# A change to a kernel

A Trainium2 kernel in Tile. Each change is traced through the code before it is run; then its result is given, and at the end why.

## The inputs

From the reference program:

~~~python
kernel_name = 'mk_conv_preact_d4_conv_nchw128_4a3cc7'
~~~

The reference program's inputs, by name, type and shape:

~~~text
x: float32 [8, 128, 64, 64]
L0_conv_conv_w: float32 [64, 64, 3, 3]
L0_conv_conv_b: float32 [64]
L0_conv_expand_w: float32 [64, 128]
L0_conv_concat_w: float32 [128, 64]
L0_conv_concat_b: float32 [64]
L0_conv_ln_g: float32 [64]
L0_conv_ln_b: float32 [64]
L0_conv_in_w: float32 [64, 256]
L0_conv_in_b: float32 [256]
L0_conv_conv1d_w: float32 [3, 128]
L0_conv_conv1d_b: float32 [128]
L0_conv_xproj_w: float32 [128, 36]
L0_conv_dt_w: float32 [4, 128]
L0_conv_dt_b: float32 [128]
L0_conv_A_log: float32 [128, 16]
L0_conv_D_ssm: float32 [128]
L0_conv_out_w: float32 [128, 64]
L0_conv_out_b: float32 [64]
L1_conv_w_down: float32 [128, 128, 9]
L1_conv_w_up: float32 [128, 128, 9]
L1_conv_w_right: float32 [128, 128, 9]
L1_conv_w_left: float32 [128, 128, 9]
L2_conv_w1: float32 [128, 128, 5, 1]
L2_conv_w3: float32 [128, 1, 3, 1]
L2_conv_w4: float32 [128, 3, 1, 8]
L3_conv_offset_w: float32 [27, 128, 3, 3]
L3_conv_offset_b: float32 [27]
L3_conv_dcn_w: float32 [128, 128, 3, 3]
L3_conv_dcn_b: float32 [128]
L3_conv_gamma: float32 [128]
L3_conv_beta: float32 [128]
~~~

## The kernel

This version passes the check below. Parts that the changes do not touch are left out, as marked.

~~~python
from contextlib import ExitStack
import numpy as np
import concourse.bass as bass
import concourse.tile as tile
from concourse import mybir
from concourse._compat import with_exitstack
from concourse.masks import make_identity
F32 = mybir.dt.float32
I32 = mybir.dt.int32
AF = mybir.ActivationFunctionType
ALU = mybir.AluOpType
PSUM = bass.MemoryType.PSUM
DRAM = bass.MemoryType.DRAM
P = 128
B, C, H, W = 8, 128, 64, 64
HW = H * W
NB2 = B // 2
GC, D, DI, N, R, KC = 64, 64, 128, 16, 4, 3
T = 512
TR = T // W
NCH = HW // T
KK = 9
SIDE = H + 3
NT = HW // P
@with_exitstack
def conv_preact_kernel(ctx: ExitStack, tc: tile.TileContext, a: dict, out: bass.AP):
    nc = tc.nc
# ... lines 28 to 34 stand in the diff
    make_identity(nc, ident)
    gmat = const.tile([P, P], F32, name="gmat")
    nc.gpsimd.memset(gmat, 0.25)
    gview = gmat.rearrange("p (g q) -> p g q", q=4)
    nc.gpsimd.affine_select(
        out=gview, in_=gview, pattern=[[-4, 32], [0, 4]], compare_op=ALU.is_ge,
        fill=0.0, base=0, channel_multiplier=1,
    )
    nc.gpsimd.affine_select(
        out=gview, in_=gview, pattern=[[4, 32], [0, 4]], compare_op=ALU.is_ge,
        fill=0.0, base=3, channel_multiplier=-1,
# ... lines 46 to 54 stand in the diff
    def group_stats(src, psum, tag):
        st = small.tile([P, 8, 6], F32, name="gn_st")
        for i in range(8):
            nc.vector.bn_stats(st[:, i, :], src[:, i * 512 : (i + 1) * 512])
        mv = small.tile([P, 2], F32, name="gn_mv")
        nc.vector.bn_aggr(mv, st.rearrange("p a s -> p (a s)"))
        ps = psum.tile([P, 512], F32, tag=tag, name="gn_ps")
        nc.tensor.matmul(ps[:, 0:1], lhsT=gmat, rhs=mv[:, 0:1], start=True, stop=True)
        gm = small.tile([P, 1], F32, name="gn_mean")
        nc.vector.tensor_copy(gm, ps[:, 0:1])
        dm = small.tile([P, 1], F32, name="gn_dm")
        nc.vector.tensor_sub(dm, mv[:, 0:1], gm)
        vv = small.tile([P, 1], F32, name="gn_vv")
        nc.vector.scalar_tensor_tensor(vv, dm, dm, mv[:, 1:2], ALU.mult, ALU.add)
        nc.tensor.matmul(ps[:, 1:2], lhsT=gmat, rhs=vv, start=True, stop=True)
        sd = small.tile([P, 1], F32, name="gn_sd")
        nc.scalar.activation(sd, ps[:, 1:2], AF.Sqrt, bias=eps)
        rs = small.tile([P, 1], F32, name="gn_rs")
        nc.vector.reciprocal(rs, sd)
# ... lines 74 to 249 stand in the diff
    with ExitStack() as ctx:
        wp = ctx.enter_context(tc.tile_pool(name="l1w", bufs=1))
        pp = ctx.enter_context(tc.tile_pool(name="l1ps", bufs=2, space=PSUM))
        for name in ("w_down", "w_up", "w_right", "w_left"):
            w = wp.tile([P, K, P], F32, name=name)
            nc.sync.dma_start(w, a[name])
            if name in ("w_down", "w_up"):
                views = [v.rearrange("p b (h w) -> p b h w", w=W) for v in X]
            else:
                views = [v.rearrange("p b (h w) -> p b w h", w=W) for v in X]
            reverse = name in ("w_up", "w_left")
            for s in range(1, H):
                cur = H - 1 - s if reverse else s
                prev = cur + 1 if reverse else cur - 1
                for i, v in enumerate(views):
                    ps = pp.tile([P, NB2, W], F32, tag=f"ps{i}", name=f"ps{i}")
                    for k in [PAD] + [k for k in range(K) if k != PAD]:
                        c0, c1 = max(0, PAD - k), min(W, W + PAD - k)
                        nc.tensor.matmul(
                            ps[:, :, c0:c1],
                            lhsT=w[:, k, :],
                            rhs=v[:, :, prev, c0 + k - PAD : c1 + k - PAD],
                            start=(k == PAD),
                            stop=(k == K - 1),
                        )
                    nc.vector.scalar_tensor_tensor(
                        v[:, :, cur, :], ps, 0.0, v[:, :, cur, :], ALU.max, ALU.add
                    )
def layer2_and_samples(tc, a, ident, slot, x1d, x3d, tables, group_stats, rows):
    nc = tc.nc
    with ExitStack() as ctx:
        wp = ctx.enter_context(tc.tile_pool(name="l2w", bufs=1))
        w2 = ctx.enter_context(tc.tile_pool(name="l2", bufs=2))
        pp = ctx.enter_context(tc.tile_pool(name="l2ps", bufs=4, space=PSUM))
        po = ctx.enter_context(tc.tile_pool(name="l2om", bufs=1, space=PSUM))
        w1 = wp.tile([P, 5, P], F32, name="w1")
        nc.sync.dma_start(w1, a["w1"])
        w3 = wp.tile([P, 3], F32, name="w3")
        nc.sync.dma_start(w3, a["w3"])
        w4s = wp.tile([P, 3, 8], F32, name="w4s")
        nc.sync.dma_start(w4s, a["w4"])
        w4 = wp.tile([P, 3, P], F32, name="w4")
        for k in range(3):
            nc.vector.tensor_copy(
                w4[:, k, :].rearrange("p (i g) -> p i g", g=8),
                w4s[:, k, :].unsqueeze(1).to_broadcast([P, 16, 8]),
            )
        offw = wp.tile([P, KK, 3 * KK], F32, name="offw")
        nc.sync.dma_start(offw, a["offset_w"])
        offb = wp.tile([3 * KK, 1], F32, name="offb")
        nc.sync.dma_start(offb, a["offset_b"])
        base_i = wp.tile([P, NT, 3, 3, 2], I32, name="base_i")
        for half in range(2):
            sl = slice(half * 64, half * 64 + 64)
            nc.gpsimd.iota(
                base_i[sl, :, :, :, 0], pattern=[[2, NT], [1, 3], [0, 3]],
                base=half - 1, channel_multiplier=0,
            )
            nc.gpsimd.iota(
                base_i[sl, :, :, :, 1], pattern=[[0, NT], [0, 3], [1, 3]],
                base=-1, channel_multiplier=1,
            )
        base = wp.tile([P, NT, 2 * KK], F32, name="base")
        nc.vector.tensor_copy(base, base_i.rearrange("p t i j c -> p t (i j c)"))
        zero = wp.tile([SIDE, 2, C], F32, name="zero")
        nc.gpsimd.memset(zero, 0.0)
        for b in range(B):
            tab = tables[b].rearrange("(y x) (q c) -> x y q c", x=SIDE, c=C)
            for q in range(4):
                gone = []
                for d in (q // 2, q % 2):
                    gone.append([(0, 2 - d), (2 - d + H, SIDE)])
                for y0, y1 in gone[0]:
                    nc.sync.dma_start(tab[:, y0:y1, q, :], zero[:, 0 : y1 - y0, :])
                yv = slice(2 - q // 2, 2 - q // 2 + H)
                for x0, x1 in gone[1]:
                    nc.sync.dma_start(
                        tab[x0:x1, yv, q, :].rearrange("x y c -> y x c"),
                        zero[0:H, 0 : x1 - x0, :],
                    )
        t1 = wp.tile([P, H + 2, W], F32, name="t1")
        nc.gpsimd.memset(t1, 0.0)
        for b in range(B):
            xb = slot(b)
            x3b = rows(xb)
            for q in range(NCH):
                s = slice(q * T, q * T + T)
                x1 = w2.tile([P, T], F32, name="x1")
                nc.sync.dma_start(x1, x1d[b][:, s])
                nc.gpsimd.tensor_add(xb[:, s], xb[:, s], x1)
            gm, rs = group_stats(xb, pp, "ps")
            xf = w2.tile([P, HW], F32, tag="xn", name="xn2", bufs=1)
            nc.vector.tensor_scalar(xf, xb, gm, rs, ALU.subtract, ALU.mult)
            xn = rows(xf)
            for g in range(NCH):
                r0 = g * TR
                ps = pp.tile([P, TR, W], F32, tag="ps", name="ps_t1")
                for k in (2, 0, 1, 3, 4):
                    o0, o1 = max(0, 2 - k - r0), min(TR, H + 2 - k - r0)
# ... lines 349 to 357 left out
            for g in range(NCH):
                r0 = g * TR
# ... lines 360 to 366 left out
                ps = pp.tile([P, TR, W], F32, tag="ps", name="ps_t4")
                for k in (1, 0, 2):
                    dx = 2 * (k - 1)
                    c0, c1 = max(0, -dx), min(W, W - dx)
# ... lines 371 to 378 left out
                xg = x3b[:, r0 : r0 + TR, :]
                nc.gpsimd.tensor_add(xg, xg, t3)
            nc.sync.dma_start(x3d[b], xb)
            gm, rs = group_stats(xb, pp, "ps")
            xf = w2.tile([P, HW], F32, tag="xn", name="xn3", bufs=1)
            nc.vector.tensor_scalar(xf, xb, gm, rs, ALU.subtract, ALU.mult)
            xn = rows(xf)
            tab = tables[b].rearrange("(y x) (q c) -> x y q c", x=SIDE, c=C)
            for t0 in range(0, NT, 4):
                ps = pp.tile([P, 4, P], F32, tag="ps", name="ps_tok")
# ... lines 389 to 393 left out
                for q in range(4):
                    dy, dx = q // 2, q % 2
# ... lines 396 to 403 left out
            for g in range(NCH):
                r0 = g * TR
                ps = pp.tile([P, TR, W], F32, tag="ps", name="ps_off")[0 : 3 * KK]
                for k in [4] + [k for k in range(KK) if k != 4]:
                    dy, dx = k // 3 - 1, k % 3 - 1
                    o0, o1 = max(0, -(r0 + dy)), min(TR, H - r0 - dy)
                    c0, c1 = max(0, -dx), min(W, W - dx)
# ... lines 411 to 450 left out
            mask = w2.tile([P, NT, KK], F32, name="mask", bufs=1)
# ... lines 452 to 462 left out
def layer3(tc, a, ident, eps, slot, x3d, tables, y_out):
    nc = tc.nc
    PAIR = 2
    G3, WT = 3, 8
    with ExitStack() as ctx:
        wp = ctx.enter_context(tc.tile_pool(name="l3w", bufs=1))
# ... lines 469 to 474 left out
        st = wp.tile([P, B * NCH, 6], F32, name="bn_st")
        with tc.tile_pool(name="l3m", bufs=1) as mp, tc.tile_pool(name="l3", bufs=2) as w2, tc.tile_pool(
            name="l3ps", bufs=2, space=PSUM
        ) as pp, tc.tile_pool(name="l3pr", bufs=1, space=PSUM) as pr_pool:
# ... lines 479 to 488 left out
            def sample(b, t, k0, wps, samp, col):
                idx, _ = views[b]
                got = w2.tile([P, G3, 4, C], F32, name="got", bufs=7)
                for k in range(G3):
                    nc.gpsimd.indirect_dma_start(
# ... lines 494 to 496 left out
                        in_offset=bass.IndirectOffsetOnAxis(ap=idx[:, t, k0 + k : k0 + k + 1], axis=0),
                    )
                prod = pr_pool.tile([P, 2, T], F32, name="prod")
                prod = prod[:, :, 0 : G3 * C].rearrange("p q (k c) -> p k q c", c=C)
                def weights(q0):
                    w = wps[:, t % WT, k0 : k0 + G3, q0 : q0 + 2]
                    return w.unsqueeze(3).to_broadcast([P, G3, 2, C])
# ... lines 504 to 507 left out
                ps = pp.tile([P, G3, P], F32, name="ps_s")
                for k in range(G3):
                    for q in range(2):
                        nc.tensor.matmul(
                            ps[:, k, :], lhsT=got[:, k, q, :], rhs=ident, start=(q == 0), stop=(q == 1)
                        )
                nc.scalar.copy(samp[:, k0 : k0 + G3, col : col + P], ps)
            def convolve(b, t0, samp):
                ps = pp.tile([P, PAIR * P], F32, name="ps_o")
                for k in range(KK):
                    nc.tensor.matmul(
                        ps, lhsT=dcn_w[:, k, :], rhs=samp[:, k, :], start=(k == 0), stop=(k == KK - 1)
                    )
                nc.scalar.activation(
                    slot(b)[:, t0 * P : (t0 + PAIR) * P], ps, AF.Identity, bias=dcn_b
                )
            with tc.manual_schedule():
# ... lines 525 to 527 left out
                for b in range(B):
                    _, wgt = views[b]
                    for t0 in range(0, NT, PAIR):
                        if t0 == NT // 2 and b + 1 < B:
                            begin(b + 1)
                        if t0 % WT == 0:
                            wps = pp.tile([P, WT, KK, 4], F32, name="wps")
                            nc.scalar.copy(wps, wgt[:, t0 : t0 + WT, :, :])
                        samp = w2.tile([P, KK, PAIR * P], F32, name="samp")
                        for j in range(PAIR):
                            for k0 in range(0, KK, G3):
                                sample(b, t0 + j, k0, wps, samp, j * P)
                                for work in later.pop(step, ()):
                                    work()
                                step += 1
                        later.setdefault(step + 1, []).append(
                            lambda b=b, t0=t0, samp=samp: convolve(b, t0, samp)
                        )
                        if (t0 + PAIR) * P % T == 0:
                            g = (t0 + PAIR) * P // T - 1
                            later.setdefault(step + 4, []).append(
                                lambda b=b, g=g: nc.vector.bn_stats(
                                    st[:, b * NCH + g, :], slot(b)[:, g * T : (g + 1) * T]
# ... lines 551 to 555 left out
        mv = wp.tile([P, 2], F32, name="bn_mv")
        nc.vector.bn_aggr(mv, st.rearrange("p a s -> p (a s)"))
        sc = wp.tile([P, 1], F32, name="bn_sc")
        nc.scalar.activation(sc, mv[:, 1:2], AF.Sqrt, bias=eps)
        nc.vector.reciprocal(sc, sc)
        nc.vector.tensor_mul(sc, sc, gamma)
        with tc.tile_pool(name="l3e", bufs=4) as ep:
            E = 2 * T
            for b in range(B):
                for g in range(HW // E):
                    s = slice(g * E, (g + 1) * E)
                    x3 = ep.tile([P, E], F32, name="x3")
                    nc.sync.dma_start(x3, x3d[b][:, s])
                    v = slot(b)[:, s]
                    nc.vector.tensor_scalar(v, v, mv[:, 0:1], sc, ALU.subtract, ALU.mult)
                    nc.scalar.activation(v, v, AF.Identity, bias=beta)
                    nc.vector.scalar_tensor_tensor(v, v, 0.1, v, ALU.mult, ALU.max)
                    nc.gpsimd.tensor_add(x3, x3, v)
                    nc.scalar.dma_start(y_out[b][:, s], x3)
def layouts(i):
    col = lambda v: v.reshape(-1, 1)
    return {
# ... lines 578 to 593 stand in the diff
        "D_ssm": col(i["L0_conv_D_ssm"]),
        "out_w": i["L0_conv_out_w"],
        "out_b": col(i["L0_conv_out_b"]),
        "w_down": i["L1_conv_w_down"].transpose(1, 2, 0),
        "w_up": i["L1_conv_w_up"].transpose(1, 2, 0),
        "w_right": i["L1_conv_w_right"].transpose(1, 2, 0),
        "w_left": i["L1_conv_w_left"].transpose(1, 2, 0),
        "w1": i["L2_conv_w1"].reshape(C, C, 5).transpose(1, 2, 0),
        "w3": i["L2_conv_w3"].reshape(C, 3),
        "w4": i["L2_conv_w4"].reshape(C, 3, 8),
        "offset_w": i["L3_conv_offset_w"].reshape(3 * KK, C, KK).transpose(1, 2, 0),
        "offset_b": col(i["L3_conv_offset_b"]),
        "dcn_w": i["L3_conv_dcn_w"].reshape(C, C, KK).transpose(1, 2, 0),
        "dcn_b": col(i["L3_conv_dcn_b"]),
        "gamma": col(i["L3_conv_gamma"]),
        "beta": col(i["L3_conv_beta"]),
    }
def kernel(**inputs):
    import concourse.bacc as _bacc
    from concourse.bass_utils import run_bass_kernel_spmd as _run
    nc = _bacc.Bacc("TRN2", target_bir_lowering=False, num_devices=1)
    arrays, args = {}, {}
    for name, v in layouts({k: np.asarray(v) for k, v in inputs.items()}).items():
        v = np.ascontiguousarray(v)
        arrays[f"in_{name}"] = v
        args[name] = nc.dram_tensor(f"in_{name}", v.shape, mybir.dt.from_np(v.dtype), kind="ExternalInput").ap()
    out = nc.dram_tensor("out", (B, C, H, W), F32, kind="ExternalOutput").ap()
# ... lines 621 to 623 left out
~~~

## The check

Each version is built for the chip and then run in the instruction-level simulator with its race detector on. The run must end, and the outputs must be finite and agree with the reference within bounds. A version can fail by a data race, a semaphore race, a deadlock, NaN or inf, wrong values, a read of memory that it has not written, or a refusal by the build. The simulator fills memory that was never written with NaN and refuses most reads of bytes that still belong to an earlier tile. Tile gives a tile its slot at its first write; tiles of one tag take their slots in the order in which the code first writes them, while other ready work may be reordered; a deadlock over slots is found when the kernel is built.

## Change 1, to the kernel above

~~~diff
--- before.py
+++ after.py
@@ -28,7 +28,6 @@
     x_in = a["x"].rearrange("b c h w -> b c (h w)")
     y_out = out.rearrange("b c h w -> b c (h w)")
     const = ctx.enter_context(tc.tile_pool(name="const", bufs=1))
-    big = ctx.enter_context(tc.tile_pool(name="big", bufs=1))
     small = ctx.enter_context(tc.tile_pool(name="small", bufs=2))
     dram = ctx.enter_context(tc.tile_pool(name="dram", bufs=1, space=DRAM))
     ident = const.tile([P, P], F32, name="ident")
@@ -46,9 +45,6 @@
     )
     eps = const.tile([P, 1], F32, name="eps")
     nc.gpsimd.memset(eps, 1e-5)
-    X = [big.tile([P, NB2, HW], F32, name=f"X{i}") for i in range(2)]
-    def slot(b):
-        return X[b // NB2][:, b % NB2, :]
     x1d = [dram.tile([C, HW], F32, name=f"x1d{b}") for b in range(B)]
     x3d = [dram.tile([C, HW], F32, name=f"x3d{b}") for b in range(B)]
     tables = [dram.tile([SIDE * SIDE, 4 * C], F32, name=f"table{b}") for b in range(B)]
@@ -74,176 +70,438 @@
         return gm, rs
     def rows(ap):
         return ap.rearrange("p (r w) -> p r w", w=W)
+    norm1 = const.tile([P, B, 2], F32, name="norm1")
+    layer0(tc, a, ident, gmat, x_in, x1d, norm1)
+    big = ctx.enter_context(tc.tile_pool(name="big", bufs=1))
+    X = [big.tile([P, NB2, HW], F32, name=f"X{i}") for i in range(2)]
+    def slot(b):
+        return X[b // NB2][:, b % NB2, :]
     for b in range(B):
-        nc.sync.dma_start(slot(b), x_in[b])
-    layer0(tc, a, slot, x1d, group_stats, rows)
+        nc.sync.dma_start(slot(b), x1d[b])
+        nc.vector.tensor_scalar(
+            slot(b), slot(b), norm1[:, b, 0:1], norm1[:, b, 1:2], ALU.subtract, ALU.mult
+        )
     layer1(tc, a, X)
     layer2_and_samples(tc, a, ident, slot, x1d, x3d, tables, group_stats, rows)
     layer3(tc, a, ident, eps, slot, x3d, tables, y_out)
-def layer0(tc, a, slot, x1d, group_stats, rows):
+def layer0(tc, a, ident, gmat, x_in, x1d, norm1):
     nc = tc.nc
+    CH = 2 * T
+    CR = CH // W
+    NCK = HW // CH
     with ExitStack() as ctx:
         wp = ctx.enter_context(tc.tile_pool(name="l0w", bufs=1))
         w2 = ctx.enter_context(tc.tile_pool(name="l0", bufs=2))
-        pb = ctx.enter_context(tc.tile_pool(name="l0bc", bufs=4, space=PSUM))
-        pm = ctx.enter_context(tc.tile_pool(name="l0ps", bufs=4, space=PSUM))
-        def load(name, shape, src):
+        pbc = ctx.enter_context(tc.tile_pool(name="l0bc", bufs=2, space=PSUM))
+        py = ctx.enter_context(tc.tile_pool(name="l0y", bufs=1, space=PSUM))
+        pcv = ctx.enter_context(tc.tile_pool(name="l0cv", bufs=2, space=PSUM))
+        pg = ctx.enter_context(tc.tile_pool(name="l0g", bufs=1, space=PSUM))
+        def load(name, shape, *parts):
             t = wp.tile(shape, F32, name=name)
-            nc.sync.dma_start(t, src)
+            for sl, src in parts:
+                nc.sync.dma_start(t[sl], src)
             return t
-        expand_w = load("expand_w", [D, 2 * D], a["expand_w"])
-        concat_w = load("concat_w", [2 * D, D], a["concat_w"])
-        in_w = load("in_w", [D, 2 * DI], a["in_w"])
-        xproj_w = load("xproj_w", [DI, R + 2 * N], a["xproj_w"])
-        dt_w = load("dt_w", [R, DI], a["dt_w"])
-        concat_b = load("concat_b", [D, 1], a["concat_b"])
-        ln_g = load("ln_g", [D, 1], a["ln_g"])
-        ln_b = load("ln_b", [D, 1], a["ln_b"])
-        in_b = load("in_b", [DI, 2], a["in_b"])
-        c1_w = load("c1_w", [DI, KC], a["conv1d_w"])
-        c1_b = load("c1_b", [DI, 1], a["conv1d_b"])
-        dt_b = load("dt_b", [DI, 1], a["dt_b"])
-        d_ssm = load("d_ssm", [DI, 1], a["D_ssm"])
-        a_neg = load("a_neg", [DI, N], a["A_log"])
-        nc.scalar.activation(a_neg, a_neg, AF.Exp)
-        nc.vector.tensor_scalar_mul(a_neg, a_neg, -1.0)
-        eps64 = wp.tile([D, 1], F32, name="eps64")
-        nc.gpsimd.memset(eps64, 1e-5)
-        conv = wp.tile([P, 9, P], F32, name="conv")
-        nc.gpsimd.memset(conv, 0.0)
-        nc.sync.dma_start(conv[GC:P, :, GC:P], a["conv_w"])
-        out_w = wp.tile([DI, P], F32, name="out_w")
-        nc.gpsimd.memset(out_w, 0.0)
-        nc.sync.dma_start(out_w[:, 0:D], a["out_w"])
-        eye = wp.tile([D, P], F32, name="eye")
-        nc.gpsimd.memset(eye, 1.0)
-        nc.gpsimd.affine_select(
-            out=eye, in_=eye, pattern=[[-1, P]], compare_op=ALU.is_equal,
-            fill=0.0, base=0, channel_multiplier=1,
-        )
-        bias = wp.tile([P, 1], F32, name="bias")
-        nc.sync.dma_start(bias[0:D, :], a["out_b"])
-        nc.sync.dma_start(bias[GC:P, :], a["conv_b"])
-        avg = wp.tile([D, D], F32, name="avg")
-        nc.gpsimd.memset(avg, 1.0 / D)
-        def product(lhsT, rhs, m=P):
-            ps = pm.tile([P, T], F32, tag="ps", name="ps")
-            nc.tensor.matmul(ps[0:m, :], lhsT=lhsT, rhs=rhs, start=True, stop=True)
-            return ps[0:m, :]
-        for b in range(B):
-            xb = slot(b)
-            gm, rs = group_stats(xb, pm, "ps")
-            xn_old = xs_old = carry_old = None
-            for g in range(NCH):
-                r0 = g * TR
-                xn = w2.tile([P, TR + 2, W], F32, name="xn")
-                if g:
-                    nc.gpsimd.tensor_copy(xn[:, 0, :], xn_old[:, TR, :])
-                n_rows = TR + (g < NCH - 1)
-                nc.vector.tensor_scalar(
-                    xn[:, 1 : 1 + n_rows, :], rows(xb)[:, r0 : r0 + n_rows, :], gm, rs,
-                    ALU.subtract, ALU.mult,
+        ALL, LO, HI = slice(0, P), slice(0, 64), slice(64, P)
+        both = lambda src: ((LO, src), (HI, src))
+        expand_t = load("expand_t", [P, D], (ALL, a["expand_t"]))
+        concat_w = load("concat_w", [P, D], (ALL, a["concat_w"]))
+        in_w = load("in_w", [P, 2 * DI], *both(a["in_w"]))
+        xproj_w = load("xproj_w", [DI, R + 2 * N], (ALL, a["xproj_w"]))
+        xdt_t = load("xdt_t", [R, DI], (slice(0, R), a["xdt_t"]))
+        dt_w = load("dt_w", [R, DI], (slice(0, R), a["dt_w"]))
+        concat_b = load("concat_b", [P, 1], *both(a["concat_b"]))
+        ln_g = load("ln_g", [P, 1], *both(a["ln_g"]))
+        ln_b = load("ln_b", [P, 1], *both(a["ln_b"]))
+        in_b = load("in_b", [DI, 2], (ALL, a["in_b"]))
+        c1_w = load("c1_w", [DI, KC], (ALL, a["conv1d_w"]))
+        c1_rows = load("c1_rows", [P, KC * DI], (ALL, a["conv1d_rows"].to_broadcast([P, KC * DI])))
+        c1_b = load("c1_b", [DI, 1], (ALL, a["conv1d_b"]))
+        dt_b = load("dt_b", [DI, 1], (ALL, a["dt_b"]))
+        d_ssm = load("d_ssm", [DI, 1], (ALL, a["D_ssm"]))
+        a_neg = load("a_neg", [DI, N], (ALL, a["A_log"]))
+        conv = load("conv", [P, 9, GC], (HI, a["conv_w"]))
+        out_w = load("out_w", [DI, D], (ALL, a["out_w"]))
+        out_b = load("out_b", [P, 1], *both(a["out_b"]))
+        bias = [
+            load("bias0", [P, 1], (HI, a["conv_b"])),
+            load("bias1", [P, 1], (LO, a["conv_b"])),
+        ]
+        with tc.manual_schedule():
+            nc.scalar.preload_act_table_set("natural_log_exp_and_others")
+            nc.vector.tensor_add(bias[0][LO], out_b[LO], concat_b[LO])
+            nc.vector.tensor_add(bias[1][HI], out_b[HI], concat_b[HI])
+            eps = wp.tile([P, 1], F32, name="eps0")
+            nc.gpsimd.memset(eps, 1e-5)
+            def ps_g(name):
+                return pg.tile([P, T], F32, tag="g", name=name)
+            avg = wp.tile([P, P], F32, name="avg")
+            nc.gpsimd.memset(avg, 0.0)
+            nc.gpsimd.memset(avg[LO, 0:D], 1.0 / D)
+            nc.gpsimd.memset(avg[HI, D:P], 1.0 / D)
+            ps = ps_g("ps_ec")
+            nc.tensor.matmul(ps[LO, 0:D], lhsT=expand_t, rhs=concat_w, start=True, stop=True)
+            ec = wp.tile([D, D], F32, name="ec")
+            nc.vector.tensor_copy(ec, ps[LO, 0:D])
+            row = wp.tile([D, 1], F32, name="row")
+            nc.vector.reduce_sum(row, ec, axis=mybir.AxisListType.X)
+            nc.vector.tensor_scalar_mul(row, row, -1.0 / D)
+            ecc = wp.tile([D, D], F32, name="ecc")
+            nc.vector.tensor_scalar_add(ecc, ec, row)
+            ps = ps_g("ps_cb")
+            nc.tensor.matmul(ps[:, 0:1], lhsT=avg, rhs=concat_b, start=True, stop=True)
+            cbc = wp.tile([P, 1], F32, name="cbc")
+            nc.vector.tensor_sub(cbc, concat_b, ps[:, 0:1])
+            ps = ps_g("ps_ib")
+            for i in range(2):
+                nc.tensor.matmul(
+                    ps[:, i : i + 1], lhsT=in_w[LO, i * DI : (i + 1) * DI], rhs=ln_b[LO], start=True, stop=True
                 )
-                mid = xn[:, 1 : 1 + TR, :].rearrange("p r w -> p (r w)")
-                ex = w2.tile([2 * D, T], F32, tag="tmp", name="ex", bufs=6)
-                nc.scalar.copy(ex, product(expand_w, mid[0:GC, :]))
-                t = w2.tile([D, T], F32, name="t")
-                nc.scalar.activation(t, product(concat_w, ex, D), AF.Identity, bias=concat_b)
-                tcen = w2.tile([D, T], F32, tag="tmp", name="tcen", bufs=6)
-                nc.vector.tensor_sub(tcen, t, product(avg, t, D))
-                sq = w2.tile([D, T], F32, tag="tmp", name="sq", bufs=6)
-                nc.gpsimd.tensor_mul(sq, tcen, tcen)
-                sd = w2.tile([D, T], F32, tag="tmp", name="sd", bufs=6)
-                nc.scalar.activation(sd, product(avg, sq, D), AF.Sqrt, bias=eps64)
-                nc.vector.reciprocal(sd, sd)
-                tn = w2.tile([D, T], F32, tag="tmp", name="tn", bufs=6)
-                nc.gpsimd.tensor_mul(tn, tcen, sd)
-                nc.gpsimd.tensor_scalar(tn, tn, ln_g, ln_b, ALU.mult, ALU.add)
-                xs = w2.tile([DI, KC - 1 + T], F32, name="xs")
-                if g:
-                    nc.gpsimd.tensor_copy(xs[:, 0 : KC - 1], xs_old[:, T : T + KC - 1])
-                else:
-                    nc.gpsimd.memset(xs[:, 0 : KC - 1], 0.0)
-                nc.scalar.activation(
-                    xs[:, KC - 1 :], product(in_w[:, 0:DI], tn), AF.Identity, bias=in_b[:, 0:1]
+            nc.vector.tensor_add(in_b, in_b, ps[:, 0:2])
+            nc.vector.tensor_scalar_mul(in_w, in_w, ln_g)
+            w_k = wp.tile([P, KC, DI], F32, name="w_k")
+            nc.vector.tensor_mul(
+                w_k, c1_rows.rearrange("p (k i) -> p k i", i=DI), in_w[:, 0:DI].unsqueeze(1).to_broadcast([P, KC, DI])
+            )
+            b_xc = wp.tile([DI, KC], F32, name="b_xc")
+            nc.vector.tensor_copy(b_xc[:, 0:1], c1_w[:, 2:3])
+            for i in (1, 2):
+                nc.vector.tensor_add(b_xc[:, i : i + 1], b_xc[:, i - 1 : i], c1_w[:, 2 - i : 3 - i])
+            nc.vector.tensor_scalar(b_xc, b_xc, in_b[:, 0:1], c1_b, ALU.mult, ALU.add)
+            ps = ps_g("ps_dt")
+            nc.tensor.matmul(ps[:, 0:DI], lhsT=xdt_t, rhs=dt_w, start=True, stop=True)
+            w_dt = wp.tile([DI, DI], F32, name="w_dt")
+            nc.vector.tensor_copy(w_dt, ps[:, 0:DI])
+            w_bc = wp.tile([DI, 2, 8, N], F32, name="w_bc")
+            for i in range(2):
+                nc.vector.tensor_copy(
+                    w_bc[:, i], xproj_w[:, R + i * N : R + (i + 1) * N].unsqueeze(1).to_broadcast([DI, 8, N])
                 )
-                zs = w2.tile([DI, T], F32, name="zs")
-                nc.scalar.activation(zs, product(in_w[:, DI:], tn), AF.Silu, bias=in_b[:, 1:2])
-                xc = w2.tile([DI, T], F32, name="xc")
-                acc = w2.tile([DI, T], F32, tag="tmp", name="acc", bufs=6)
-                nc.vector.tensor_scalar(
-                    acc, xs[:, 0:T], c1_w[:, 0:1], c1_b, ALU.mult, ALU.add
+            nc.scalar.activation(a_neg, a_neg, AF.Exp)
+            nc.vector.tensor_scalar_mul(a_neg, a_neg, -1.0)
+            quad = wp.tile([P, 32], F32, name="quad")
+            nc.vector.tensor_copy(quad, ident[:, 0:32])
+            for j in range(1, 4):
+                nc.vector.tensor_add(quad, quad, ident[:, 32 * j : 32 * j + 32])
+            m_u = wp.tile([P, 4, 8, N], F32, name="m_u")
+            nc.vector.tensor_copy(
+                m_u, quad.rearrange("p (r d) -> p r d", d=8).unsqueeze(3).to_broadcast([P, 4, 8, N])
+            )
+            m_dt = wp.tile([P, 4, 8, N], F32, name="m_dt")
+            nc.vector.tensor_mul(
+                m_dt, m_u, a_neg.unsqueeze(1).unsqueeze(1).to_broadcast([P, 4, 8, N])
+            )
+            m_y = wp.tile([P, 4, 32], F32, name="m_y")
+            nc.gpsimd.memset(m_y, 1.0)
+            nc.gpsimd.affine_select(
+                out=m_y, in_=m_y, pattern=[[128, 4], [-16, 32]], compare_op=ALU.is_ge,
+                fill=0.0, base=0, channel_multiplier=1,
+            )
+            nc.gpsimd.affine_select(
+                out=m_y, in_=m_y, pattern=[[-128, 4], [16, 32]], compare_op=ALU.is_ge,
+                fill=0.0, base=15, channel_multiplier=-1,
+            )
+            def norms(mv, gm, rs, name):
+                ps = ps_g("ps_gn")
+                nc.tensor.matmul(ps[:, 0:1], lhsT=gmat, rhs=mv[:, 0:1], start=True, stop=True)
+                nc.vector.tensor_copy(gm, ps[:, 0:1])
+                dm = w2.tile([P, 2], F32, name=f"{name}_dm")
+                nc.vector.tensor_sub(dm[:, 0:1], mv[:, 0:1], gm)
+                nc.vector.scalar_tensor_tensor(
+                    dm[:, 1:2], dm[:, 0:1], dm[:, 0:1], mv[:, 1:2], ALU.mult, ALU.add
                 )
-                for k in range(1, KC):
-                    nc.vector.scalar_tensor_tensor(
-                        acc, xs[:, k : k + T], c1_w[:, k : k + 1], acc, ALU.mult, ALU.add
-                    )
-                nc.scalar.activation(xc, acc, AF.Silu)
-                dtr = w2.tile([R, T], F32, name="dtr")
-                nc.scalar.copy(dtr, product(xproj_w[:, 0:R], xc, R))
-                pv = product(dt_w, dtr)
-                e = w2.tile([DI, T], F32, tag="tmp", name="e", bufs=6)
-                nc.scalar.activation(e, pv, AF.Abs, bias=dt_b)
-                nc.scalar.activation(e, e, AF.Exp, scale=-1.0)
-                dt = w2.tile([DI, T], F32, name="dt")
-                nc.vector.tensor_scalar(dt, pv, dt_b, 0.0, ALU.add, ALU.max)
-                lost = w2.tile([DI, T], F32, tag="tmp", name="lost", bufs=6)
-                nc.vector.tensor_scalar(lost, e, 1.0, 1.0, ALU.add, ALU.subtract)
-                nc.gpsimd.tensor_sub(lost, e, lost)
-                nc.scalar.activation(e, e, AF.Ln, bias=1.0)
-                nc.gpsimd.tensor_add(e, e, lost)
-                nc.gpsimd.tensor_add(dt, dt, e)
-                u = w2.tile([DI, T], F32, name="u")
-                nc.gpsimd.tensor_mul(u, dt, xc)
-                y = w2.tile([DI, T], F32, name="y")
-                carry = w2.tile([DI, N], F32, name="carry")
-                for n in range(N):
-                    col_b, col_c = (
-                        xproj_w[:, i : i + 1].to_broadcast([DI, DI]) for i in (R + n, R + N + n)
-                    )
-                    da = w2.tile([DI, T], F32, name="da", bufs=3)
-                    nc.scalar.activation(da, dt, AF.Exp, scale=a_neg[:, n : n + 1])
-                    bn = pb.tile([DI, T], F32, tag="bc", name="bn")
-                    nc.tensor.matmul(bn, lhsT=col_b, rhs=xc, start=True, stop=True)
-                    cn = pb.tile([DI, T], F32, tag="bc", name="cn")
-                    nc.tensor.matmul(cn, lhsT=col_c, rhs=xc, start=True, stop=True)
-                    h = w2.tile([DI, T], F32, name="h", bufs=4)
-                    nc.vector.tensor_mul(h, u, bn)
+                ps = ps_g("ps_gv")
+                nc.tensor.matmul(ps[:, 0:1], lhsT=gmat, rhs=dm[:, 1:2], start=True, stop=True)
+                nc.scalar.activation(dm[:, 0:1], ps[:, 0:1], AF.Ln, bias=eps)
+                nc.scalar.activation(rs, dm[:, 0:1], AF.Exp, scale=-0.5)
+            total = B * NCK
+            norm0 = {}
+            S = {}
+            events = {}
+            def at(when, what):
+                events.setdefault(when, []).append(what)
+            def plan_stats(b, t0):
+                st = w2.tile([P, 8, 6], F32, name="st0")
+                def part(i):
+                    xs = w2.tile([P, T], F32, name="x_st")
+                    nc.sync.dma_start(xs, x_in[b][:, i * T : (i + 1) * T])
+                    at_next = lambda: nc.vector.bn_stats(st[:, i, :], xs)
+                    return at_next
+                def done():
+                    mv = w2.tile([P, 2], F32, name="mv0")
+                    nc.vector.bn_aggr(mv, st.rearrange("p a s -> p (a s)"))
+                    gm = w2.tile([P, 1], F32, name="gm0")
+                    rs = w2.tile([P, 1], F32, name="rs0")
+                    norms(mv, gm, rs, "n0")
+                    norm0[b] = gm, rs
+                for i in range(8):
+                    box = {}
+                    at(t0 + 2 * i, lambda i=i, box=box: box.update(f=part(i)))
+                    at(t0 + 2 * i + 3, lambda box=box: box["f"]())
+                at(t0 + 19, done)
+            def plan_chunk(c):
+                b, g = c // NCK, c % NCK
+                r0 = g * CR
+                t0 = 16 * c
+                s = S[c] = {}
+                lo, hi = max(0, r0 - 1), min(H, r0 + CR + 1)
+                first = lo - (r0 - 1)
+                n_rows = hi - lo
+                def load_x():
+                    s["xr"] = w2.tile([P, CR + 2, W], F32, name="xr", bufs=4)
+                    nc.sync.dma_start(
+                        s["xr"][:, first : first + n_rows, :], x_in[b].rearrange("p (r w) -> p r w", w=W)[:, lo:hi, :]
+                    )
+                def normalize():
+                    gm, rs = norm0[b]
+                    s["xn"] = w2.tile([P, CR + 2, W], F32, name="xn", bufs=4)
+                    sl = slice(first, first + n_rows)
+                    nc.vector.tensor_scalar(s["xn"][:, sl, :], s["xr"][:, sl, :], gm, rs, ALU.subtract, ALU.mult)
+                def half_x(h, rows=LO):
+                    return s["xn"][rows, 1 + 8 * h : 9 + 8 * h, :].rearrange("p r w -> p (r w)")
+                def t_product():
+                    s["ps_t"] = ps_g("ps_t")
+                    for h, sl in enumerate((LO, HI)):
+                        nc.tensor.matmul(s["ps_t"][sl, :], lhsT=ecc, rhs=half_x(h), start=True, stop=True)
+                def t_square():
+                    s["tc"] = w2.tile([P, T], F32, name="tcen")
+                    s["sq"] = w2.tile([P, T], F32, name="sq")
+                    nc.scalar.activation(s["sq"], s["ps_t"], AF.Square, bias=cbc)
+                    nc.scalar.activation(s["tc"], s["ps_t"], AF.Identity, bias=cbc)
+                def t_var():
+                    s["ps_v"] = ps_g("ps_var")
+                    nc.tensor.matmul(s["ps_v"], lhsT=avg, rhs=s["sq"], start=True, stop=True)
+                def t_rs():
+                    nc.scalar.activation(s["sq"], s["ps_v"], AF.Ln, bias=eps)
+                    nc.scalar.activation(s["sq"], s["sq"], AF.Exp, scale=-0.5)
+                def t_norm():
+                    q = s["q"] = w2.tile([P, KC - 1 + T], F32, name="q")
+                    if g == 0:
+                        nc.gpsimd.memset(q[LO, 0 : KC - 1], 0.0)
+                    nc.gpsimd.tensor_mul(q[:, KC - 1 :], s["tc"], s["sq"])
+                def t_edge():
+                    q = s["q"]
+                    if g:
+                        nc.scalar.copy(q[LO, 0 : KC - 1], S[c - 1]["q"][HI, T:])
+                    nc.scalar.copy(q[HI, 0 : KC - 1], q[LO, T:])
+                def xs_product():
+                    q = s["q"]
+                    s["ps_x"] = [pcv.tile([P, T], F32, tag="cv", name="ps_x") for _ in range(2)]
+                    for k in range(KC):
+                        for h, sl in enumerate((LO, HI)):
+                            nc.tensor.matmul(
+                                s["ps_x"][h], lhsT=w_k[sl, k, :], rhs=q[sl, k : k + T],
+                                start=(k == 0), stop=(k == KC - 1),
+                            )
+                def z_product():
+                    q = s["q"]
+                    s["ps_z"] = [pcv.tile([P, T], F32, tag="cv", name="ps_z") for _ in range(2)]
+                    for h, sl in enumerate((LO, HI)):
+                        nc.tensor.matmul(
+                            s["ps_z"][h], lhsT=in_w[sl, DI:], rhs=q[sl, KC - 1 :], start=True, stop=True
+                        )
+                def xs_silu():
+                    xc = s["xc"] = w2.tile([DI, 2, T], F32, name="xc", bufs=3)
+                    for h in range(2):
+                        ps = s["ps_x"][h]
+                        edge = KC - 1 if g == 0 and h == 0 else 0
+                        nc.scalar.activation(xc[:, h, edge:], ps[:, edge:], AF.Silu, bias=b_xc[:, 2:3])
+                        for i in range(edge):
+                            nc.scalar.activation(
+                                xc[:, h, i : i + 1], ps[:, i : i + 1], AF.Silu, bias=b_xc[:, i : i + 1]
+                            )
+                def z_silu():
+                    zs = s["zs"] = w2.tile([DI, 2, T], F32, name="zs", bufs=3)
+                    for h in range(2):
+                        nc.scalar.activation(zs[:, h], s["ps_z"][h], AF.Silu, bias=in_b[:, 1:2])
+                    nc.scalar.preload_act_table_set("natural_log_exp_and_others")
+                def v_product(h):
+                    s["ps_dt"] = ps_g("ps_v")
+                    nc.tensor.matmul(s["ps_dt"], lhsT=w_dt, rhs=s["xc"][:, h], start=True, stop=True)
+                def v_exp(h):
+                    e = s["e", h] = w2.tile([DI, T], F32, name="e")
+                    rv = s["rv", h] = w2.tile([DI, T], F32, name="rv")
+                    ln = s["ln", h] = w2.tile([DI, T], F32, name="ln")
+                    nc.scalar.activation(e, s["ps_dt"], AF.Abs, bias=dt_b)
+                    nc.scalar.activation(rv, s["ps_dt"], AF.Relu, bias=dt_b)
+                    nc.scalar.activation(e, e, AF.Exp, scale=-1.0)
+                    nc.scalar.activation(ln, e, AF.Ln, bias=1.0)
+                def v_round(h):
+                    w = s["w", h] = w2.tile([DI, T], F32, name="w")
+                    nc.vector.tensor_scalar(w, s["e", h], 1.0, 1.0, ALU.add, ALU.subtract)
+                def v_sum(h):
+                    if h == 0:
+                        s["dt"] = w2.tile([DI, 2, T], F32, name="dt")
+                        s["u"] = w2.tile([DI, 2, T], F32, name="u")
+                    e, w = s["e", h], s["w", h]
+                    nc.gpsimd.tensor_sub(w, e, w)
+                    nc.gpsimd.tensor_add(w, w, s["ln", h])
+                    nc.gpsimd.tensor_add(s["dt"][:, h], w, s["rv", h])
+                    nc.gpsimd.tensor_mul(s["u"][:, h], s["dt"][:, h], s["xc"][:, h])
+                def bc_product(i, h):
+                    s["ps_bc"] = ps_g("ps_bc")
+                    nc.tensor.matmul(
+                        s["ps_bc"], lhsT=w_bc[:, i].rearrange("p d n -> p (d n)"), rhs=s["xc"][:, h],
+                        start=True, stop=True,
+                    )
+                def bc_copy(i, h):
+                    if i == 0:
+                        s["bc", h] = w2.tile([P, 2, T], F32, name="bc", bufs=3)
+                    nc.scalar.copy(s["bc", h][:, i], s["ps_bc"])
+                def y_gate(h):
+                    y = s["y", h] = w2.tile([DI, T], F32, name="y", bufs=3)
+                    nc.vector.scalar_tensor_tensor(y, s["xc"][:, h], d_ssm, s["ps_y", h], ALU.mult, ALU.add)
+                def y_mul(h):
+                    y = s["y", h]
+                    nc.gpsimd.tensor_mul(y, y, s["zs"][:, h])
+                taps = [4] + [k for k in range(9) if k != 4]
+                def conv_taps(ks):
+                    if 4 in ks:
+                        s["ps_c"] = [pcv.tile([P, T], F32, tag="cv", name="ps_c") for _ in range(2)]
+                        for h, sl in enumerate((LO, HI)):
+                            nc.tensor.matmul(s["ps_c"][h][sl], lhsT=ec, rhs=half_x(h), start=True, stop=False)
+                    for k in ks:
+                        dy, dx = k // 3 - 1, k % 3 - 1
+                        for h, sl in enumerate((HI, LO)):
+                            q0 = r0 + 8 * h
+                            o0, o1 = max(0, -(q0 + dy)), min(TR, H - q0 - dy)
+                            c0, c1 = max(0, -dx), min(W, W - dx)
+                            nc.tensor.matmul(
+                                s["ps_c"][h].rearrange("p (r w) -> p r w", w=W)[sl, o0:o1, c0:c1],
+                                lhsT=conv[HI, k, :],
+                                rhs=s["xn"][HI, 1 + 8 * h + o0 + dy : 1 + 8 * h + o1 + dy, c0 + dx : c1 + dx],
+                                start=(k == 4), stop=(k == taps[-1]),
+                            )
+                def y_product():
+                    for h, sl in enumerate((LO, HI)):
+                        nc.tensor.matmul(s["ps_c"][h][sl], lhsT=out_w, rhs=s["y", h], start=False, stop=True)
+                def out_relu():
+                    res = s["res"] = w2.tile([P, 2, T], F32, name="res")
+                    ps = s["ps_c"]
+                    nc.scalar.activation(res[:, 0], ps[0], AF.Relu, bias=bias[0])
+                    nc.scalar.activation(res[HI, 1], ps[1][LO], AF.Relu, bias=bias[1][LO])
+                    nc.scalar.activation(res[LO, 1], ps[1][HI], AF.Relu, bias=bias[1][HI])
+                def out_add():
+                    res = s["res"]
+                    xr = s["xr"][:, 1 : 1 + CR, :].rearrange("p r w -> p (r w)")
+                    res = res.rearrange("p h t -> p (h t)")
+                    nc.gpsimd.tensor_add(res, res, xr)
+                    nc.sync.dma_start(x1d[b][:, g * CH : (g + 1) * CH], res)
+                def out_stats():
+                    if g == 0:
+                        s["st"] = w2.tile([P, 8, 6], F32, name="st1")
+                    else:
+                        s["st"] = S[c - 1]["st"]
+                    for h in range(2):
+                        nc.vector.bn_stats(s["st"][:, 2 * g + h, :], s["res"][:, h])
+                    if g == NCK - 1:
+                        mv = w2.tile([P, 2], F32, name="mv1")
+                        nc.vector.bn_aggr(mv, s["st"].rearrange("p a s -> p (a s)"))
+                        norms(mv, norm1[:, b, 0:1], norm1[:, b, 1:2], "n1")
+                at(t0 - 33, load_x)
+                at(t0 - 29, normalize)
+                at(t0 - 26, t_product)
+                at(t0 - 25, t_square)
+                at(t0 - 24, t_var)
+                at(t0 - 23, t_rs)
+                at(t0 - 22, t_norm)
+                at(t0 - 20, t_edge)
+                at(t0 - 15, xs_product)
+                at(t0 - 14, xs_silu)
+                at(t0 - 14, z_product)
+                at(t0 - 14, z_silu)
+                for h in range(2):
+                    at(t0 - 12 + h, lambda h=h: v_product(h))
+                    at(t0 - 11 + h, lambda h=h: v_exp(h))
+                    at(t0 - 10 + h, lambda h=h: v_round(h))
+                    at(t0 - 9 + 2 * h, lambda h=h: v_sum(h))
+                for i, h in ((0, 0), (1, 0), (0, 1), (1, 1)):
+                    when = t0 - 5 + 2 * h + i
+                    at(when, lambda i=i, h=h: bc_product(i, h))
+                    at(when + 1, lambda i=i, h=h: bc_copy(i, h))
+                for h in range(2):
+                    at(t0 + 8 * h + 10, lambda h=h: y_gate(h))
+                    at(t0 + 8 * h + 11, lambda h=h: y_mul(h))
+                for i, ks in enumerate((taps[0:1], taps[1:3], taps[3:5], taps[5:7], taps[7:9])):
+                    at(t0 + 22 + i, lambda ks=ks: conv_taps(ks))
+                at(t0 + 26, y_product)
+                at(t0 + 27, out_relu)
+                at(t0 + 28, out_add)
+                at(t0 + 33, out_stats)
+            def where(i):
+                return i // 16, i // 8 % 2, i // 2 % 4, 2 * (i % 2)
+            steps = {}
+            def spread(i, mask, src):
+                c, h, r, j0 = where(i)
+                for j in (0, 1):
+                    q = slice(32 * (j0 + j), 32 * (j0 + j) + 32)
+                    nc.tensor.matmul(
+                        steps[i]["bc"][:, j, :],
+                        lhsT=mask[q, r].rearrange("p d n -> p (d n)"),
+                        rhs=S[c][src][q, h, :],
+                        start=True, stop=True,
+                    )
+            def step_decay(i):
+                steps[i] = {"bc": pbc.tile([P, 2, T], F32, name="bc_ps")}
+                spread(i, m_dt, "dt")
+                da = steps[i]["da"] = w2.tile([P, 2, T], F32, name="da")
+                nc.scalar.activation(da, steps[i]["bc"], AF.Exp)
+            def step_scan(i):
+                c, h, r, j0 = where(i)
+                s, st = S[c], steps[i]
+                if r == 0 and j0 == 0:
+                    s["carry", h] = w2.tile([P, 4, 4], F32, name="carry")
+                nc.vector.tensor_mul(
+                    st["bc"], st["bc"], s["bc", h][:, 0].unsqueeze(1).to_broadcast([P, 2, T])
+                )
+                hb = st["hb"] = w2.tile([P, 2, T], F32, name="hb", bufs=5)
+                for j in (0, 1):
+                    if h:
+                        start = s["carry", 0][:, r, j0 + j : j0 + j + 1]
+                    elif c % NCK:
+                        start = S[c - 1]["carry", 1][:, r, j0 + j : j0 + j + 1]
+                    else:
+                        start = 0.0
                     nc.vector.tensor_tensor_scan(
-                        h, da, h, carry_old[:, n : n + 1] if g else 0.0, ALU.mult, ALU.add
-                    )
-                    nc.gpsimd.tensor_copy(carry[:, n : n + 1], h[:, T - 1 : T])
-                    if n:
-                        nc.vector.tensor_mul(h, h, cn)
-                        nc.gpsimd.tensor_add(y, y, h)
-                    else:
-                        nc.vector.tensor_mul(y, h, cn)
-                nc.vector.scalar_tensor_tensor(y, xc, d_ssm, y, ALU.mult, ALU.add)
-                nc.gpsimd.tensor_mul(y, y, zs)
-                ps = pm.tile([P, T], F32, tag="ps", name="ps_out")
-                ps3 = rows(ps)
-                taps = [4] + [k for k in range(9) if k != 4]
-                for k in taps:
-                    dy, dx = k // 3 - 1, k % 3 - 1
-                    o0, o1 = max(0, -(r0 + dy)), min(TR, H - r0 - dy)
-                    c0, c1 = max(0, -dx), min(W, W - dx)
+                        hb[:, j, :], st["da"][:, j, :], st["bc"][:, j, :], start, ALU.mult, ALU.add
+                    )
+            def step_carry(i):
+                c, h, r, j0 = where(i)
+                nc.scalar.copy(S[c]["carry", h][:, r, j0 : j0 + 2], steps[i]["hb"][:, :, T - 1])
+            def step_weigh(i):
+                c, h, r, j0 = where(i)
+                hb = steps[i]["hb"]
+                nc.gpsimd.tensor_mul(hb, hb, S[c]["bc", h][:, 1].unsqueeze(1).to_broadcast([P, 2, T]))
+            def round_sum(i):
+                c, h, r, _ = where(i)
+                if r == 0:
+                    S[c]["ps_y", h] = py.tile([DI, T], F32, name="ps_y")
+                for j in range(4):
                     nc.tensor.matmul(
-                        ps3[:, o0:o1, c0:c1],
-                        lhsT=conv[:, k, :],
-                        rhs=xn[:, 1 + o0 + dy : 1 + o1 + dy, c0 + dx : c1 + dx],
-                        start=(k == 4),
-                        stop=False,
-                    )
-                nc.tensor.matmul(ps, lhsT=eye, rhs=t, start=False, stop=False)
-                nc.tensor.matmul(ps, lhsT=out_w, rhs=y, start=False, stop=True)
-                res = w2.tile([P, T], F32, name="res")
-                nc.scalar.activation(res, ps, AF.Relu, bias=bias)
-                xg = xb[:, g * T : (g + 1) * T]
-                nc.gpsimd.tensor_add(xg, xg, res)
-                xn_old, xs_old, carry_old = xn, xs, carry
-            nc.sync.dma_start(x1d[b], xb)
-            gm, rs = group_stats(xb, pm, "ps")
-            nc.vector.tensor_scalar(xb, xb, gm, rs, ALU.subtract, ALU.mult)
+                        S[c]["ps_y", h][32 * j : 32 * j + 32, :],
+                        lhsT=m_y[:, r, :],
+                        rhs=steps[i + j // 2]["hb"][:, j % 2, :],
+                        start=(r == 0), stop=(r == 3),
+                    )
+            n_steps = 16 * total
+            for c in range(total):
+                plan_chunk(c)
+                if c % NCK == 0:
+                    plan_stats(c // NCK, 16 * c - 57)
+            for i in range(min(events), n_steps + 40):
+                if 0 <= i + 1 < n_steps:
+                    step_decay(i + 1)
+                if 0 <= i - 1 < n_steps:
+                    step_carry(i - 1)
+                if 0 <= i + 1 < n_steps:
+                    spread(i + 1, m_u, "u")
+                if 0 <= i < n_steps:
+                    step_scan(i)
+                if 0 <= i - 1 < n_steps:
+                    step_weigh(i - 1)
+                for what in events.pop(i, ()):
+                    what()
+                if i % 2 and 0 <= i - 3 < n_steps:
+                    round_sum(i - 3)
 def layer1(tc, a, X):
     nc = tc.nc
     K, PAD = 9, 4
@@ -578,16 +836,18 @@
         "x": i["x"],
         "conv_w": i["L0_conv_conv_w"].transpose(1, 2, 3, 0).reshape(GC, 9, GC),
         "conv_b": col(i["L0_conv_conv_b"]),
-        "expand_w": i["L0_conv_expand_w"],
+        "expand_t": i["L0_conv_expand_w"].transpose(1, 0),
         "concat_w": i["L0_conv_concat_w"],
         "concat_b": col(i["L0_conv_concat_b"]),
         "ln_g": col(i["L0_conv_ln_g"]),
         "ln_b": col(i["L0_conv_ln_b"]),
         "in_w": i["L0_conv_in_w"],
         "in_b": i["L0_conv_in_b"].reshape(2, DI).transpose(1, 0),
+        "conv1d_rows": i["L0_conv_conv1d_w"].reshape(1, -1),
         "conv1d_w": i["L0_conv_conv1d_w"].transpose(1, 0),
         "conv1d_b": col(i["L0_conv_conv1d_b"]),
         "xproj_w": i["L0_conv_xproj_w"],
+        "xdt_t": i["L0_conv_xproj_w"][:, 0:R].transpose(1, 0),
         "dt_w": i["L0_conv_dt_w"],
         "dt_b": col(i["L0_conv_dt_b"]),
         "A_log": i["L0_conv_A_log"],
~~~

### Trace

1. Hunks in order.
- Hunks 1–2: pool `big`, `X` and `slot` move to after `layer0`.
- Hunk 3, caller: adds `norm1` [128,8,2]; `X` is loaded from `x1d` and normalised.
- Hunk 3, `layer0`: PSUM pools `l0bc`, `l0y`, `l0cv`, `l0g`; folded weights; masks `m_u`, `m_dt`, `m_y`; an event list under `manual_schedule`; 32 chunks of 1024 pixels, 16 steps each.
- Hunk 4: layouts `expand_t`, `conv1d_rows`, `xdt_t`.

2. PSUM space. `bc_ps` [128,2,512] fp32 is 2 banks × 2 bufs = 4. `ps_y` 1, tag `cv` 2, tag `g` 1. Total 8 of 8.

3. SBUF per partition, pool `l0`, in KiB: x_st 4, xr 18, xn 18, tcen 4, sq 4, q about 4.1, xc 12, zs 12, e/rv/ln/w 16, dt 8, u 8, bc 12, y 6, res 8, da 8, hb 20, about 163 with small tiles. `l0w` is about 15: conv 2.25, m_u 2, m_dt 2, c1_rows 1.5, w_k 1.5, in_w 1, w_bc 1, the rest small. The total near 180 is under 208, and `big` (128) opens only after these pools close.

4. Slots of `bc_ps`. At trip i, `step_decay(i+1)` allocates tile i+1 while tile i is live until `step_scan(i)`. Tile i-1 had its last reader in trip i-1, so two slots suffice. Within one tile: dt matmuls, ScalarE `Exp` into `da`, u matmuls with `start=True`, VectorE in-place multiply, scans. These are same-tile dependencies that Tile tracks.

5. Row tiles in `spread`. With j0 = 0, j = 0 uses rows 0–31 and writes `[:, 0, :]`, and j = 1 uses rows 32–63 and writes `[:, 1, :]`, one bank each. Tile i+1 may reuse the banks of tile i-1, which has the same j0, and VectorE reads stand between the two uses. The two row groups of one trip never meet in a bank.

6. Other row-tile pairs. The Trainium skill, PSUM — Partial Sum Buffer, states that two TensorE writes from different row tiles of one tiling mode into one bank × quadrant collide, while different quadrants are independent.
- `xs_product`, `z_product`: LO rows go to tile 0, HI rows to tile 1, separate banks.
- `conv_taps`: `ec` (rows 0–63) writes `ps_c[0][LO]` and `ps_c[1][HI]`; conv (rows 64–127) writes `ps_c[0][HI]` and `ps_c[1][LO]`. Each bank is shared by two row tiles, but on disjoint quadrants.
- `y_product` (128 rows) accumulates onto the `ec` half only, after other matmuls.
By bank × quadrant no pair collides. A check made per whole bank would flag the conv pair; this remains the open risk.

7. Written-bits. In `ps_c`, the start of tap 4 clears only its own quadrants, so the `ec` partial sum keeps its bits and `out_w` with `start=False` adds to it. Tap 4 covers the full 8×64 window. In `round_sum`, each j writes quadrant j with `start=(r == 0)`, four independent groups. In `ps_ib`, the second start clears bits of column 0, not its data, and nothing accumulates there afterwards.

8. Tag `cv` in time, chunk c at t0 = 16c. `ps_x`/`ps_z` of chunk c+2 occupy t0+17 and t0+18, in the order xs_product, xs_silu, z_product, z_silu. `ps_c` of chunk c lives t0+22 to t0+27. The next `ps_x` comes at t0+33. The uses do not overlap.

9. Tag `g`, one slot, times modulo 16: ps_t 6→7, ps_var 8→9, ps_v 4→5 and 5→6, ps_bc 11→12 through 14→15, `out_stats` norms at 1, `plan_stats` done at 16c−38, which is 10. At time 5, `v_product(1)` was appended after `v_exp(0)` (loop h = 0 first). At time 6, `v_exp(1)` of chunk c precedes `t_product` of chunk c+1, planned later. At 12, `bc_copy(0,0)` was appended before `bc_product(1,0)`. Every reader is traced before the next writer.

10. `ps_y`, one slot. h = 0: first write at t0+3, last `round_sum` at t0+9, `y_gate` at t0+10. h = 1: first write at t0+11, last t0+17, gate t0+18. The next chunk writes at t0+19. The slot is free each time.

11. SBUF tag depths.
- `xr`, 4: written t0−33, last read t0+28; the fifth tile comes at t0+31.
- `xn`, 4: t0−29 to t0+26; reuse at t0+35.
- `xc`, 3: t0−14 to t0+18; `zs` to t0+19; reuse at t0+34.
- `dt`, `u`, 2: t0−9 to t0+14; reuse at t0+23.
- `bc`, 3: (c,1) is last read at t0+16; its slot's next tile (c+2,0) is written at t0+28. (c,0) is last read at t0+8; (c+1,1) is written at t0+14.
- `hb`, 5: step k is last read at k+3 at the latest; reuse at k+5.
- `carry`, 2: (c−1,1) is last read at t0+7; (c,1) is first written at t0+9. (c,0) is read until t0+15; (c+1,0) is written at t0+17.
- `q`, 2: the previous chunk's tile is read at t0−20, and its slot is rewritten at t0−6.
- `y`, 3; `res`, 2; `x_st`, 2 (load at +2i, read at +2i+3, reuse +2i+4): all released before reuse.
No slot cycle appears.

12. Unwritten reads. For g = 0, `first` = 1 and 17 rows are loaded; row 0 is unwritten, and dy = −1, h = 0 gives o0 = 1, so reading starts at row 1. For g = 3, rows 0–16 are written; h = 1, q0 = 56, dy = 1 gives o1 = 7, rows 10 to 16. `out_add` reads rows 1–16. `q[LO,0:2]` comes from memset or the previous HI tail, `q[HI,0:2]` from `q[LO,T:]`. `conv[LO]` is never read. `bias0[LO]` and `bias1[HI]` are written by the adds. `norm0[b]` is set at t0−38, before `normalize` at t0−29. `dt[:,1]` is written at t0−7.

13. Quadrant rule. The Trainium skill, VectorE: DVE Perf Modes, states that two SBUF inputs starting on different partitions are refused. `out_b[HI]` with `concat_b[HI]` match, and the rest start at 0. The scan and `y_gate` take one PSUM tensor each. GpSimd operands are all SBUF. `ps_y` at partition 96 and lhsT at row 96 are among the allowed tile positions 0/32/64/96. The cross-half ScalarE moves (`res[HI,1]` from `ps[1][LO]`) shift by 64; the Trainium skill does not say more on ScalarE partition shifts.

14. Values. `spread` output p = 16d+n takes channel 32(j0+j)+8r+d. `m_y` keeps 128r+p−16c ≥ 0 and 15−128r−p+16c ≥ 0, so p//16 = c−8r, which places it at column 8r+d of quadrant j. `hb` for j comes from step i+j//2, index j%2, matching j0. `ecc` and `cbc` centre t over output features; `ps_ib` uses unscaled `in_w` before the `ln_g` multiply. `b_xc` column 0 = w2·b + c1_b for time 0, column 1 adds w1, column 2 all three, matching the zero padding. `conv1d_rows` is (k, i) order, as `c1_w` is its transpose. For h = 1, `bias1[LO]` = conv_b feeds channels 64–127 and `bias1[HI]` feeds 0–63, agreeing with the old layout. `exp(-0.5·ln(v+eps))` replaces sqrt and reciprocal, within table accuracy.

15. Weighing. Space, slots, written-bits, first writes and algebra all close. The riskiest new access is the sharing of each `ps_c` bank by two row tiles, closed at quadrant level by `enumerate((LO, HI))` against `enumerate((HI, LO))`. Second comes a builder refusal of `preload_act_table_set` or a partition-96 operand, which no printed line shows. The version is expected to pass.

Verdict before the run: it passes the check (chance of passing: 62 in 100).

### Result

The version passed the check.

## Why change 1 passed

A near version deadlocked:

~~~text
DeadlockException: Deadlock detected!
Tile x_st_750 (needed by I-751, InstDMACopy from kernel.py::226) is waiting for a slot of tag 'x_st' (without tag= or offset=, a tile's tag is its name) of pool 'l0' (bufs=2); all of that tag's slots are held by x_st_668, x_st_708.
Tile bc_687 (needed by I-688, InstTensorCopy from kernel.py::349) is waiting for a slot of tag 'bc' (without tag= or offset=, a tile's tag is its name) of pool 'l0' (bufs=2); all of that tag's slots are held by bc_368, bc_646.
Tile ps_bc_689 (needed by I-690, InstMatmult from kernel.py::342) is waiting for a slot of tag 'g' of pool 'l0g' (bufs=1); all of that tag's slots are held by ps_bc_666.
[cut]
~~~

From that version to this one:

~~~diff
--- before.py
+++ after.py
@@ -346,5 +346,5 @@
                 def bc_copy(i, h):
                     if i == 0:
-                        s["bc", h] = w2.tile([P, 2, T], F32, name="bc")
+                        s["bc", h] = w2.tile([P, 2, T], F32, name="bc", bufs=3)
                     nc.scalar.copy(s["bc", h][:, i], s["ps_bc"])
                 def y_gate(h):
@@ -427,5 +427,5 @@
                 at(t0 + 27, out_relu)
                 at(t0 + 28, out_add)
-                at(t0 + 31, out_stats)
+                at(t0 + 33, out_stats)
             def where(i):
                 return i // 16, i // 8 % 2, i // 2 % 4, 2 * (i % 2)
@@ -487,5 +487,5 @@
                 plan_chunk(c)
                 if c % NCK == 0:
-                    plan_stats(c // NCK, 16 * c - 33 - 20)
+                    plan_stats(c // NCK, 16 * c - 57)
             for i in range(min(events), n_steps + 40):
                 if 0 <= i + 1 < n_steps:
~~~

Several tags are only just deep enough for the event timetable, and `bc` is the one that the near version left a slot short. `bc_copy(0,h)` first writes tile (c,0) at t0−4 and (c,1) at t0−2, while (c−1,1) is read by `step_weigh` until t0. Three tiles are live at t0−2, and `name="bc", bufs=3` provides the slots. The rule comes from the message: a first write waits while every slot of its tag is held.

With two slots, bc_687 waits on bc_368 and bc_646. The likely cycle runs through ScalarE. `step_carry` queues behind the stalled copy, `step_weigh` overwrites `hb` only after that read, and so bc_368 is never released. ps_bc_689 waits because ps_bc_666 is unread, and x_st_750 is likely a knock-on. The build gives no program, so nothing reaches a chip.

The other two edits protect the single `g` slot (not run separately; the message is cut). `ps_bc` holds it over times 14→15 modulo 16. `out_stats` at `t0 + 31` falls on 15, and `done` at 16c−34 falls on 14, so `norms` would claim the slot before `bc_copy(1,1)`. `t0 + 33` and `16 * c - 57` move them to 1 and 10.

The pass does not settle the `ps_c` banks on a chip. The Trainium skill, PSUM — Partial Sum Buffer, quotes AWS that different row tiles cannot access one bank together.

The trace in hindsight. Steps 11 and 9 decided it. The `bc` reuse times (t0+28, t0+14) and the `g` times (1, 10, 11→15) recount correctly. Step 6 is false in one attribution: "while different quadrants are independent". The PSUM page measures that for two different engines; for row tiles its AWS quote names the whole bank, and its measurement covers only one bank × quadrant. Step 15 closes `ps_c` on that reading, so the chip question stays open. The result settles that the check accepts the shared banks, `preload_act_table_set`, the partition-96 operands and the ScalarE shifts by 64. Steps 8 to 11 assumed that `manual_schedule` keeps the traced order, which no printed line states.

To carry over. In a hand-timed event schedule, list each tag's first write and last read per tile, and check that the number live at once never exceeds `bufs`. For a one-slot PSUM tag, include the occasional users such as `norms`, and check the order within one tick.
